# A change to a kernel

A Trainium2 kernel in raw Bass. Each change is traced through the code before it is run; then its result is given, and at the end why.

## The inputs

From the reference program:

~~~python
kernel_name = 'mk_early_fusion_d2_tok_img768_r4_3024fa'
~~~

The reference program's inputs, by name, type and shape:

~~~text
x: float32 [16, 3, 128, 128]
txt: float32 [16, 32, 192]
L0_tok_ln_weight: float32 [3840]
L0_tok_ln_bias: float32 [3840]
L0_tok_proj_weight: float32 [192, 3840]
L0_tok_proj_bias: float32 [192]
L0_attn_W_reduce: float32 [192, 96]
L0_attn_b_reduce: float32 [96]
L0_attn_W_qkv: float32 [96, 288]
L0_attn_b_qkv: float32 [288]
L0_attn_W_proj: float32 [96, 192]
L0_attn_b_proj: float32 [192]
L0_ffn_w_router: float32 [192, 8]
L0_ffn_wi: float32 [8, 192, 768]
L0_ffn_wo: float32 [8, 768, 192]
L1_attn_w_qkv: float32 [576, 192]
L1_attn_w_proj: float32 [192, 192]
L1_attn_b_proj: float32 [192]
L1_ffn_slot_params: float32 [192, 8, 4]
L1_ffn_scale: float32 []
L1_ffn_W_down: float32 [8, 192, 24]
L1_ffn_b_down: float32 [8, 24]
L1_ffn_W_up: float32 [8, 24, 192]
L1_ffn_b_up: float32 [8, 192]
~~~

## The kernel

This version passes the check below. Parts that the changes do not touch are left out, as marked.

~~~python
from contextlib import ExitStack
import concourse.bass as bass
from concourse import mybir
ALU = mybir.AluOpType
ACT = mybir.ActivationFunctionType
F32 = mybir.dt.float32
AX_X = mybir.AxisListType.X
B, C, IMG, PATCH = 16, 3, 128, 16
SIDE = IMG // PATCH
IMG_TOK = SIDE * SIDE
TXT_TOK = 32
N = IMG_TOK + TXT_TOK
D = 192
HD = D // 2
PAIRS = B // 2
PATCH_DIM = PATCH * PATCH * 5 * C
K_IN = C * PATCH * PATCH
K_HALO = C * 4 * PATCH
KT_IN = K_IN // 128
KT = KT_IN + 2
HALO2 = K_HALO - 128
W_TILES = 5 * KT_IN + 1
C1, HEADS0, HDIM0, SEGS = 96, 12, 8, 4
SEG = N // SEGS
GRP = 4
NGRP = HEADS0 // GRP
PADSEG = 32
SCALE0 = float(HDIM0) ** -0.5
E, F = 8, 768
S = 2 * N
CAP = int(2 * 1.25 * S / E)
PADCAP = 64
FT = F // 128
SLOTS = PAIRS * CAP
NS, PS_, HS = 8, 4, 24
NP = NS * PS_
LN_EPS = 1e-5
L1_EPS = 1e-12
L2_EPS = 1e-6
TINY = 1e-18
CONSTS = [("ident", 128), ("ones", 128), ("tri", 96), ("l1mask", 96), ("iota", CAP), ("vmask", 32),
# ... lines 42 to 46 left out
CONST_W = _at
def build(nc, xin, xhalo, txt, wtok, wtok2, lnw, lnb, tokbias, consts, wred, bred, wqkv0, bqkv0, wproj0, bproj0,
          wrouter, wi, wo, wq1, wkv1, wproj1, bproj1, slots, lscale, wdown, bdown, wup, bup, out):
    with ExitStack() as ctx:
        def sb(name, shape, dt=F32):
            return ctx.enter_context(nc.sbuf_tensor("sb_" + name, shape, dt))
        sems = {}
        def sem(name):
            if name not in sems:
                sems[name] = ctx.enter_context(nc.semaphore(name))
            return sems[name]
        PS = ctx.enter_context(nc.psum_tensor("banks", [128, 8, 512], F32))
        cst = sb("cst", [128, CONST_W])
        def const(name, rows=128):
            a, w = CONST_AT[name]
            return cst[0:rows, a:a + w]
# ... lines 63 to 73 left out
        w_eff = shared2[:, 2 * nx:2 * nx + KT * (D + 1)].rearrange("k (t n) -> k t n", t=KT)
# ... lines 75 to 107 left out
        logits_all = sb("logits", [N, B + 4, E])
        logits = logits_all[:, 4:]
        r_top = sb("r_top", [N, 6, B])
        r_e = sb("r_e", [N, 6, B, E])
        slot_of = sb("slot_of", [N, B, E])
        gate_of = sb("gate_of", [N, B, E])
# ... lines 114 to 116 left out
        comb = shared3[:, 0:4 * E * PADCAP].rearrange("t (q p e c) -> t q p e c", q=2, p=2, e=E)
# ... lines 118 to 156 left out
        def stand(eng):
            eng.sem_inc(sem("carried_" + ("ve" if eng is nc.vector else "pe")), 1)
        def flip(dst, src):
            rows = src.shape[0]
            return nc.tensor.transpose(dst, src, ident[0:rows, 0:rows])
        block = ctx.enter_context(nc.Block())
        @block.sync
        def _(sp):
            sp.dma_start(cst[:], consts).then_inc(sem("cst_in"), 16)
            sp.dma_start(ln_w[:], lnw).then_inc(sem("lnwb_in"), 16)
            sp.dma_start(ln_b[:], lnb).then_inc(sem("lnwb_in"), 16)
            sp.dma_start(tok_bias[:], tokbias.partition_broadcast(128)).then_inc(sem("tokbias_in"), 16)
            for c in range(3):
                a, b = c * 10, (c + 1) * 10 + (c == 2)
                sp.dma_start(w_tok[:, a:b], wtok[:, a:b]).then_inc(sem(f"wtok_in{c}"), 16)
            sp.dma_start(w_tok2[:], wtok2).then_inc(sem("wtok2_in"), 16)
            sp.dma_start(h[IMG_TOK:N], txt.rearrange("b t d -> t b d")).then_inc(sem("txt_in"), 16)
            for q in range(2):
                sp.dma_start(x_k[:, q, 0:KT - 1], xin[q]).then_inc(sem(f"x_in{q}"), 16)
                sp.dma_start(x_k[0:HALO2, q, KT - 1], xhalo[q]).then_inc(sem(f"x_in{q}"), 16)
            with sp.Fori(1, PAIRS // 2) as i:
                for q in range(2):
                    sp.wait_ge(sem("tok_ps"), i * 2 + (q - 1))
                    sp.dma_start(x_k[:, q, 0:KT - 1], xin[bass.ds(i * 2 + q, 1)]).then_inc(sem(f"x_in{q}"), 16)
                    sp.dma_start(x_k[0:HALO2, q, KT - 1], xhalo[bass.ds(i * 2 + q, 1)]).then_inc(sem(f"x_in{q}"), 16)
            n = 0
            for dst, src in [(w_red[:], wred), (b_red[:], bred), (w_qkv0[:], wqkv0), (b_qkv0[:], bqkv0),
                             (w_proj0[:], wproj0), (b_proj0[:], bproj0.partition_broadcast(N)),
                             (w_router[:], wrouter)]:
                sp.dma_start(dst, src).then_inc(sem("attn0_in"), 16)
            for dst, src in [(w_q1[:], wq1), (w_kv1[:], wkv1), (w_proj1[:], wproj1),
                             (b_proj1[:], bproj1.partition_broadcast(N)), (slot_raw[:], slots),
                             (l_scale[:], lscale.partition_broadcast(HD)), (w_down[:], wdown), (b_down[:], bdown),
                             (w_up[:], wup), (b_up[:], bup)]:
                sp.dma_start(dst, src).then_inc(sem("layer1_in"), 16)
            with sp.Fori(0, E // 2) as i:
                for q in range(2):
                    sp.wait_ge(sem("eo_ps"), i * 4 + 2 * q + 2)
                    sp.dma_start(wi_sl[:, q], wi[bass.ds(i * 2 + q, 1)]).then_inc(sem(f"wexp_in{q}"), 16)
                    sp.dma_start(wo_sl[:, q], wo[bass.ds(i * 2 + q, 1)]).then_inc(sem(f"wexp_in{q}"), 16)
            out_v = out.rearrange("b t d -> t b d")
            for b in range(0, B, 4):
                sp.wait_ge(sem("y_added"), b + 4)
                sp.dma_start(out_v[:, b:b + 4], h[:, b:b + 4]).then_inc(sem("stored"), 16)
            sp.wait_ge(sem("stored"), 16 * (B // 4))
        @block.gpsimd
        def _(gp):
            gp.memset(qT[:], 0.0).then_inc(sem("pads_zero"), 1)
            gp.memset(h_all[:, 0:4], 0.0).then_inc(sem("pads_zero"), 1)
            gp.memset(h_all[:, B + 4:B + 8], 0.0).then_inc(sem("pads_zero"), 1)
            gp.wait_ge(sem("w_eff"), KT)
            gp.wait_ge(sem("bias_row_ps"), 1)
            gp.memset(shared[:], 0.0).then_inc(sem("pads_zero"), 1)
            gp.wait_ge(sem("cst_in"), 16)
            gp.tensor_copy(w_eff[:, :, D], const("mult")).then_inc(sem("mult_ready"), 1)
            gp.wait_ge(sem("attn0_in"), 16 * 7)
            def keep_normalized(i):
                gp.wait_ge(sem("r_xn"), i * 4 + 4)
                gp.tensor_copy(xn2_all[:, bass.ds(i * 4, 4), :], xnr[:]).then_inc(sem("r_kept"), 1)
            with gp.Fori(0, B // 4) as i:
                gp.wait_ge(sem("a_xn"), i * 4 + 4)
                for p in range(4):
                    hp = h_all[:, bass.ds(i * 4 + (4 + p), 1), :]
                    gp.tensor_tensor(hp, hp, b_proj0[:].unsqueeze(1), ALU.add).then_inc(sem("h_biased"), 1)
                keep_normalized(i)
            keep_normalized(B // 4)
            with gp.Fori(0, PAIRS // 2) as i:
                for q in range(2):
                    gp.wait_ge(sem("disp_ps"), i * 4 + 2 * q + 2)
                    if q == 0:
                        gp.wait_ge(sem("r_kept"), B // 4 + 1)
                    gp.tensor_copy(x_disp[:, q], xn2[:, bass.ds(i * 4 + 2 * q, 2), :]).then_inc(sem("xdisp"), 1)
            gp.wait_ge(sem("layer1_in"), 16 * 10)
            gp.wait_ge(sem("xeT"), 2 * PAIRS + 4)
            gp.memset(shared3[:], 0.0).then_inc(sem("pads_zero"), 1)
            with gp.Fori(0, B // 4) as i:
                gp.wait_ge(sem("b_xn"), i * 4 + 4)
                for p in range(4):
                    hp = h[:, bass.ds(i * 4 + p, 1), :]
                    gp.tensor_tensor(hp, hp, b_proj1[:].unsqueeze(1), ALU.add).then_inc(sem("h_biased"), 1)
        @block.tensor
        def _(pe):
# ... lines 239 to 242 left out
            for t in range(W_TILES):
                if t % 10 == 0 and t < 30:
                    pe.wait_ge(sem(f"wtok_in{t // 10}"), 16)
                nc.tensor.matmul(PS[:, 0, 0:D], ln_b[:, t:t + 1].to_broadcast([128, 128]), w_tok[:, t],
                                 start=(t == 0), stop=False)
            pe.wait_ge(sem("wtok2_in"), 16)
            nc.tensor.matmul(PS[:, 0, 0:D], ln_b[0:HALO2, W_TILES:W_TILES + 1].to_broadcast([HALO2, 128]), w_tok2[:],
                             start=False, stop=True).then_inc(sem("bias_row_ps"), 1)
            pe.wait_ge(sem("w_eff"), KT)
            for t in range(KT):
                rows = 128 if t < KT - 1 else HALO2
                mm = nc.tensor.matmul(PS[:, 1, 0:D], ones[0:rows], w_eff[0:rows, t, 0:D], start=(t == 0), stop=(t == KT - 1))
            mm.then_inc(sem("col_sum_ps"), 1)
            pe.wait_ge(sem("mult_ready"), 1)
            with pe.Fori(0, PAIRS // 2) as i:
                for q in range(2):
                    pe.wait_ge(sem(f"x_in{q}"), i * 32 + 32)
                    pe.wait_ge(sem("tok_mid"), i * 2 + q + 1)
                    for t in range(KT):
                        rows = 128 if t < KT - 1 else HALO2
                        nc.tensor.matmul(PS[:, 2 + q, 0:D + 1], x_k[0:rows, q, t], w_eff[0:rows, t],
                                         start=(t == 0), stop=(t == KT - 1))
                    pe.wait_ge(sem("x_sq"), i * 2 + q + 1)
                    for t in range(KT):
                        rows = 128 if t < KT - 1 else HALO2
                        mm = nc.tensor.matmul(PS[:, 2 + q, 200:201], x_sq[0:rows, q, t], const("mult")[0:rows, t:t + 1],
                                              start=(t == 0), stop=(t == KT - 1))
                    mm.then_inc(sem("tok_ps"), 1)
            pe.wait_ge(sem("attn0_in"), 16 * 7)
            pe.wait_ge(sem("pads_zero"), 4)
            def route_products(i):
                for q in range(2):
                    pe.wait_ge(sem("r_xn"), i * 4 + 2 * q + 2)
                    if not isinstance(i, int):
                        pe.wait_ge(sem("a_vexp"), i * 4 + 2 * q + 2)
                    for p in range(2):
                        for kh in range(2):
                            mm = flip(PS[0:HD, 4 * q + 3, (kh * 2 + p) * N:(kh * 2 + p + 1) * N],
                                      xnr[:, 2 * q + p, kh * HD:(kh + 1) * HD])
                    mm.then_inc(sem("r_xnT_ps"), 1)
                for q in range(2):
                    pe.wait_ge(sem("r_xnT"), i * 2 + q + 1)
                    for p in range(2):
                        for kh in range(2):
                            mm = nc.tensor.matmul(PS[0:N, 4 * q + 3, 4 * N + p * E:4 * N + (p + 1) * E],
                                                  xnT[:, q, kh, p * N:(p + 1) * N], w_router[:, kh],
                                                  start=(kh == 0), stop=(kh == 1))
                    mm.then_inc(sem("r_logit_ps"), 1)
            with pe.Fori(0, B // 4) as i:
                for q in range(2):
                    pe.wait_ge(sem("a_xn"), i * 4 + 2 * q + 2)
                    for p in range(2):
                        for kh in range(2):
                            mm = flip(PS[0:HD, 4 * q, (kh * 2 + p) * N:(kh * 2 + p + 1) * N],
                                      xn[:, 2 * q + p, kh * HD:(kh + 1) * HD])
                    mm.then_inc(sem("a_xnT_ps"), 1)
                for q in range(2):
                    pe.wait_ge(sem("a_xnT"), i * 2 + q + 1)
                    for kh in range(2):
                        mm = nc.tensor.matmul(PS[0:C1, 4 * q + 1, 0:2 * N], w_red[:, kh], xnT[:, q, kh],
                                              start=(kh == 0), stop=(kh == 1))
                    mm.then_inc(sem("a_xr_ps"), 1)
                for q in range(2):
                    pe.wait_ge(sem("a_xrT"), i * 4 + 2 * q + 1)
                    for j in range(2):
                        mm = nc.tensor.matmul(PS[0:C1, 4 * q, j * 2 * N:(j + 1) * 2 * N], w_qkv0[:, j * C1:(j + 1) * C1],
                                              xrT[:, q], start=True, stop=True)
                    mm.then_inc(sem("a_qk_ps"), 1)
                for q in range(2):
                    pe.wait_ge(sem("a_xrT"), i * 4 + 2 * q + 2)
                    for p in range(2):
                        for s in range(SEGS):
                            mm = nc.tensor.matmul(PS[0:GRP * SEG, 4 * q + 2 + p, s * C1:(s + 1) * C1],
                                                  xr_rep[:, q, p * SEGS + s].rearrange("c r t -> c (r t)"),
                                                  w_qkv0[:, 2 * C1:3 * C1], start=True, stop=True)
                        mm.then_inc(sem("a_v_ps"), 1)
                for q in range(2):
                    pe.wait_ge(sem("a_qT"), i * 2 + q + 1)
                    pe.wait_ge(sem("a_kexp"), i * 2 + q + 1)
                    stand(pe)
                    for g in range(NGRP):
                        if g == 2:
# ... lines 325 to 348 left out
                                mm = nc.tensor.matmul(
                                    PS[g * 32:g * 32 + 32, 4 * q + 1, p * N + s * SEG:p * N + (s + 1) * SEG],
                                    v_exp[:, q, p, s, g * 32:g * 32 + 32], probT[:, q, p, g, s * PADSEG:s * PADSEG + SEG],
                                    start=True, stop=True)
                    mm.then_inc(sem("a_oT_ps"), 1)
                for q in range(2):
                    pe.wait_ge(sem("a_oT"), i * 2 + q + 1)
                    for p in range(2):
                        mm = nc.tensor.matmul(PS[0:N, 4 * q + 2, p * D:(p + 1) * D], oT[:, q, p * N:(p + 1) * N], w_proj0[:],
                                              start=True, stop=True)
                    mm.then_inc(sem("a_proj_ps"), 1)
            route_products(B // 4)
            pe.wait_ge(sem("r_choice"), 2)
            tri, one96 = const("tri", N), ones[0:N, 0:N]
            first, second = r_e[:, 2].rearrange("t (g p) e -> t p g e", p=2), r_e[:, 4].rearrange("t (g p) e -> t p g e", p=2)
            for k, p, terms in [(0, 0, [(tri, first[:, 0])]),
                                (0, 1, [(one96, first[:, 0]), (tri, first[:, 1])]),
                                (1, 0, [(one96, first[:, 0]), (one96, first[:, 1]), (tri, second[:, 0])]),
                                (1, 1, [(one96, first[:, 0]), (one96, first[:, 1]), (one96, second[:, 0]),
                                        (tri, second[:, 1])])]:
                dst = PS[0:N, 3, (k * 2 + p) * PAIRS * E:(k * 2 + p + 1) * PAIRS * E]
                for j, (lhs, rhs) in enumerate(terms):
                    mm = nc.tensor.matmul(dst, lhs, rhs, start=(j == 0), stop=(j == len(terms) - 1))
            mm.then_inc(sem("r_count_ps"), 1)
            with pe.Fori(0, PAIRS // 2) as i:
                for q in range(2):
                    pe.wait_ge(sem("xdisp"), i * 2 + q + 1)
                    pe.wait_ge(sem("onehot"), i * 4 + 2 * q + 2)
                    pe.wait_ge(sem("xeT"), i * 4 + 2 * q + 2)
                    for dh in range(2):
                        for p in range(2):
                            mm = nc.tensor.matmul(PS[0:HD, 4 + 2 * q + dh, 0:E * CAP],
                                                  x_disp[:, q, p, dh * HD:(dh + 1) * HD], onehot[:, q, p],
                                                  start=(p == 0), stop=(p == 1))
                        mm.then_inc(sem("disp_ps"), 1)
            pe.wait_ge(sem("xeT"), 2 * PAIRS + 4)
            with pe.Fori(0, E // 2) as i:
                for q in range(2):
                    pe.wait_ge(sem(f"wexp_in{q}"), i * 32 + 32)
                    for f in range(FT):
                        pe.wait_ge(sem("hidT"), i * 2 * FT + q * FT + f + 1)
                        for kh in range(2):
                            mm = nc.tensor.matmul(PS[:, f % 2, 0:SLOTS], wi_sl[:, q, kh, f * 128:(f + 1) * 128],
                                                  xeT[:, kh, bass.ds(i * 2 + q, 1)].rearrange("k e g c -> k (e g c)"),
                                                  start=(kh == 0), stop=(kh == 1))
                        mm.then_inc(sem("hid_ps"), 1)
                    for half in range(2):
                        pe.wait_ge(sem("e_out"), i * 8 + 4 * q + 2 * half + 2)
                        for gp_ in range(2):
                            for f in range(FT):
                                if half == 0 and gp_ == 0:
                                    pe.wait_ge(sem("hidT"), i * 2 * FT + q * FT + f + 3)
                                for z in range(2):
                                    g = half * 4 + gp_ * 2 + z
                                    mm = nc.tensor.matmul(PS[64 * z:64 * z + CAP, 2 + half, gp_ * D:(gp_ + 1) * D],
                                                          hidT[:, q, f, g * CAP:(g + 1) * CAP], wo_sl[:, q, f],
                                                          start=(f == 0), stop=(f == FT - 1), skip_group_check=True)
                        mm.then_inc(sem("eo_ps"), 1)
            pe.wait_ge(sem("e_out"), 4 * E + 4)
            pe.wait_ge(sem("layer1_in"), 16 * 10)
            def turn_comb(i):
                for q in range(2):
                    for p in range(2):
                        pe.wait_ge(sem("comb"), i * 4 + 2 * q + p + 1)
                        for ep in range(E // 2):
                            mm = flip(PS[:, 4 * q + p, ep * N:(ep + 1) * N],
                                      comb[:, q, p, 2 * ep:2 * ep + 2].rearrange("t e c -> t (e c)"))
                        mm.then_inc(sem("combT_ps"), 1)
            def combine(i):
                for q in range(2):
                    for p in range(2):
                        pe.wait_ge(sem("combT"), i * 4 + 2 * q + p + 1)
                        for ep in range(E // 2):
                            mm = nc.tensor.matmul(PS[0:N, 4 * q + 2, p * D:(p + 1) * D], combT[:, q, p, ep],
                                                  e_out[:, bass.ds(i * 2 + q, 1), ep].rearrange("s g d -> s (g d)"),
                                                  start=(ep == 0), stop=(ep == E // 2 - 1))
                    mm.then_inc(sem("moe_ps"), 1)
# ... lines 426 to 478 left out
            LAST = B // 4 - 1
# ... lines 480 to 560 left out
        def _(act):
            def rsqrt_seed(var, tmp, dst, eps, done):
                nc.scalar.activation(tmp, var, ACT.Ln, bias=eps).then_inc(sem("act_ln"), 1)
                act.wait_ge(sem("act_ln"), done)
                return nc.scalar.activation(dst, tmp, ACT.Exp, scale=-0.5)
# ... lines 566 to 579 left out
            act.wait_ge(sem("attn0_in"), 16 * 7)
            act.wait_ge(sem("pads_zero"), 4)
            def norm_seed(i):
                act.wait_ge(sem("a_mv"), i * 4 + 4)
                rsqrt_seed(mv[:, :, 1], rs_tmp[0:N, 0], rs_tmp[0:N, 1], eps[0:N],
                           i * 2 + LN0 + 1).then_inc(sem("a_seed"), 1)
            def route_seed(i):
                act.wait_ge(sem("r_mv"), i * 4 + 4)
                rsqrt_seed(mv[:, :, 1], rs_tmp[0:N, 0], rs_tmp[0:N, 1], eps[0:N],
                           i * 2 + LN0 + 2).then_inc(sem("r_seed"), 1)
            def route_drain(i):
                for q in range(2):
                    act.wait_ge(sem("r_xnT_ps"), i * 2 + q + 1)
                    nc.scalar.copy(xnT[:, q].rearrange("k a t -> k (a t)"), PS[0:HD, 4 * q + 3, 0:4 * N]
                                   ).then_inc(sem("r_xnT"), 1)
                for q in range(2):
                    act.wait_ge(sem("r_logit_ps"), i * 2 + q + 1)
                    nc.scalar.copy(logits_all[:, bass.ds(i * 4 + 2 * q, 2), :],
                                   PS[0:N, 4 * q + 3, 4 * N:4 * N + 2 * E].rearrange("t (p e) -> t p e", p=2)
                                   ).then_inc(sem("r_logit"), 1)
            norm_seed(0)
            with act.Fori(0, B // 4) as i:
                for q in range(2):
                    act.wait_ge(sem("a_xnT_ps"), i * 2 + q + 1)
                    nc.scalar.copy(xnT[:, q].rearrange("k a t -> k (a t)"), PS[0:HD, 4 * q, 0:4 * N]).then_inc(sem("a_xnT"), 1)
                route_seed(i)
                for q in range(2):
                    act.wait_ge(sem("a_xr_ps"), i * 2 + q + 1)
                    nc.scalar.activation(xrT[:, q], PS[0:C1, 4 * q + 1, 0:2 * N], ACT.Identity, bias=b_red[:]
                                         ).then_inc(sem("a_xrT"), 1)
                    nc.scalar.activation(xr_rep[:, q], PS[0:C1, 4 * q + 1, 0:2 * N].rearrange("c (a t) -> c a t", t=SEG)
                                         .unsqueeze(2).to_broadcast([C1, 2 * SEGS, GRP, SEG]), ACT.Identity, bias=b_red[:]
                                         ).then_inc(sem("a_xrT"), 1)
                for q in range(2):
                    act.wait_ge(sem("a_kexp"), i * 2 + q + 1)
                    nc.scalar.activation(qT[:, q, :, :, 0:SEG],
                                         PS[0:C1, 4 * q, 0:2 * N].rearrange("c (p s t) -> c p s t", p=2, s=SEGS),
                                         ACT.Identity, bias=b_qkv0[:, 0:1]).then_inc(sem("a_qT"), 1)
                for q in range(2):
                    act.wait_ge(sem("a_sub"), i * 2 + q + 1)
                    nc.scalar.activation(prob[:, q], prob[:, q], ACT.Exp, scale=SCALE0).then_inc(sem("a_exp"), 1)
                route_drain(i)
                norm_seed(i + 1)
                for q in range(2):
                    for p in range(2):
                        act.wait_ge(sem("a_probT_ps"), i * 4 + 2 * q + p + 1)
                        nc.scalar.copy(probT[:, q, p].rearrange("k g t -> k (g t)"),
                                       PS[0:GRP * SEG, 4 * q + (0 if p else 3), 0:NGRP * 128]).then_inc(sem("a_probT"), 1)
                for q in range(2):
                    act.wait_ge(sem("a_oT_ps"), i * 2 + q + 1)
                    nc.scalar.activation(oT[:, q], PS[0:C1, 4 * q + 1, 0:2 * N], ACT.Identity, bias=b_qkv0[:, 2:3]
                                         ).then_inc(sem("a_oT"), 1)
            route_seed(B // 4)
            route_drain(B // 4)
            LN1 = LN0 + 2 * (B // 4) + 3
            act.wait_ge(sem("r_shift"), 1)
            nc.scalar.activation(r_e[:, 1], r_e[:, 0], ACT.Exp).then_inc(sem("r_exp"), 1)
            with act.Fori(0, PAIRS // 2) as i:
                for q in range(2):
                    for dh in range(2):
                        act.wait_ge(sem("disp_ps"), i * 4 + 2 * q + dh + 5)
                        nc.scalar.copy(xeT[:, dh, :, bass.ds(i * 2 + q, 1)].rearrange("k e g c -> k e (g c)"),
                                       PS[0:HD, 4 + 2 * q + dh, 0:E * CAP].rearrange("k (e c) -> k e c", e=E)
                                       ).then_inc(sem("xeT"), 1)
            act.wait_ge(sem("slot_ss"), 1)
# ... lines 645 to 652 left out
            def drain_comb(i):
                for q in range(2):
                    for p in range(2):
                        act.wait_ge(sem("combT_ps"), i * 4 + 2 * q + p + 1)
                        nc.scalar.copy(combT[:, q, p].rearrange("s e t -> s (e t)"), PS[:, 4 * q + p, 0:E // 2 * N]
                                       ).then_inc(sem("combT"), 1)
            def linear_seed(i):
                act.wait_ge(sem("b_mv"), i * 4 + 4)
                rsqrt_seed(mv[:, :, 1], rs_tmp[0:N, 0], rs_tmp[0:N, 1], eps[0:N], i + LN1 + 1).then_inc(sem("b_seed"), 1)
            def drain_inputs(i):
                for q in range(2):
                    act.wait_ge(sem("b_xnT_ps"), i * 2 + q + 1)
                    nc.scalar.copy(xnT[:, q].rearrange("k a t -> k (a t)"), PS[0:HD, 4 * q + 3, 0:4 * N]
                                   ).then_inc(sem("b_xnT"), 1)
            def drain_keys(i):
                for q in range(2):
                    for p in range(2):
                        act.wait_ge(sem("b_kv"), i * 4 + 2 * q + p + 1)
                        nc.scalar.activation(abs_k[:, q, p], PS[0:N, 4 * q + p, 0:D], ACT.Abs).then_inc(sem("b_absk"), 1)
                    act.wait_ge(sem("b_q_ps"), i * 2 + q + 1)
                    nc.scalar.copy(q1T[:, q].rearrange("k a t -> k (a t)"), PS[0:HD, 4 * q + 2, 0:4 * N]).then_inc(sem("b_q1T"), 1)
            def drain_outputs(i):
                for q in range(2):
                    act.wait_ge(sem("b_oT_ps"), i * 2 + q + 1)
                    nc.scalar.copy(o1T[:, q].rearrange("k p a t -> k (p a t)"), PS[0:HD, 4 * q, 0:4 * N]
                                   ).then_inc(sem("b_o1T"), 1)
            def soft_seed(j):
                act.wait_ge(sem("s_var"), 2 * j + 2)
                rsqrt_seed(soft_st[:, 0:2], soft_st[:, 2:4], soft_st[:, 4:6], 0.0, LN2 + j + 1).then_inc(sem("s_seed"), 1)
            def soft_drain(j):
                act.wait_ge(sem("s_dsp_ps"), j + 1)
                if j > 0:
                    act.wait_ge(sem("s_xt_ps"), j)
                nc.scalar.copy(dsp[:], PS[0:N, 5, 0:128]).then_inc(sem("s_dsp"), 1)
                act.wait_ge(sem("s_cmbT_ps"), j + 1)
                nc.scalar.copy(cmbT[:, j], PS[:, 6, 0:N]).then_inc(sem("s_cmbT"), 1)
                act.wait_ge(sem("s_xt_ps"), j + 1)
                nc.scalar.copy(x_tT[:, :, j * 128:(j + 1) * 128], PS[0:HD, 7, 0:256].rearrange("k (a s) -> k a s", a=2)
                               ).then_inc(sem("s_xtT"), 1)
            LAST = B // 4 - 1
# ... lines 693 to 726 left out
        def _(ve):
            def refine(var, eps, seed, t, dst, base, per, i, k):
                def tick(ins, j):
                    ins.then_inc(sem("dve_newton"), 1)
                    ve.wait_ge(sem("dve_newton"), i * (4 * per) + (base + 4 * k + j))
                tick(ve.scalar_tensor_tensor(t[0], var, eps, seed, ALU.add, ALU.mult), 1)
                tick(ve.tensor_tensor(t[1], t[0], seed, ALU.mult), 2)
                tick(ve.tensor_scalar(t[2], t[1], -0.5, 1.5, ALU.mult, ALU.add), 3)
                tick(ve.tensor_tensor(dst, t[2], seed, ALU.mult), 4)
# ... lines 736 to 741 left out
            for t in range(KT - 1):
                shifts = range(5 * t, 5 * t + 5) if t < KT_IN else range(5 * t, 5 * t + 1)
                for k in shifts:
# ... lines 745 to 752 left out
                    if k == shifts[-1]:
                        ins.then_inc(sem("w_eff"), 1)
                    else:
                        ins.then_inc(sem("fold"), 1)
                        n += 1
            ve.wait_ge(sem("wtok2_in"), 16)
            ve.tensor_scalar(w_eff[0:HALO2, KT - 1, 0:D], w_tok2[:], ln_w[0:HALO2, W_TILES:W_TILES + 1], None,
                             ALU.mult).then_inc(sem("w_eff"), 1)
            ve.wait_ge(sem("bias_row_ps"), 1)
            ve.wait_ge(sem("tokbias_in"), 16)
# ... lines 763 to 768 left out
            with ve.Fori(0, PAIRS // 2) as i:
                for q in range(2):
# ... lines 771 to 783 left out
                    for p in range(2):
                        rows = slice(p * IMG_TOK, (p + 1) * IMG_TOK)
                        ve.scalar_tensor_tensor(h[0:IMG_TOK, bass.ds(i * 4 + 2 * q + p, 1), :].rearrange("t b d -> t (b d)"),
                                                tok_mid[rows], st[rows, 9:10], bias_row[rows], ALU.mult, ALU.add
                                                ).then_inc(sem("h_tok"), 1)
            NW0 = 4 * PAIRS
            def moments(i, np_, name, base, per, at=4):
                stand(ve)
                for p in range(np_):
                    ve.bn_stats(stat6[:, p], h_all[:, bass.ds(i * np_ + (at + p), 1), :].rearrange("t b d -> t (b d)")
                                ).then_inc(sem("stat6"), 1)
                for p in range(np_):
                    ve.wait_ge(sem("stat6"), i * per + (base + p + 1))
                    stand(ve)
                    ve.bn_aggr(mv[:, p], stat6[:, p]).then_inc(sem(name + "_mv"), 1)
            def normalize(i, np_, name, dst, scale, at=4):
                for p in range(np_):
                    ve.tensor_scalar(dst[:, p], h_all[:, bass.ds(i * np_ + (at + p), 1), :].rearrange("t b d -> t (b d)"),
                                     mv[:, p, 0:1], scale[0:N, p:p + 1], ALU.subtract, ALU.mult).then_inc(sem(name), 1)
            tmp4 = [rs_tmp[0:N, 2], rs_tmp[0:N, 3], rs_tmp[0:N, 4]]
            ve.wait_ge(sem("txt_in"), 16)
            ve.wait_ge(sem("h_tok"), B)
            ve.wait_ge(sem("attn0_in"), 16 * 7)
            hm = const("headmask", C1).unsqueeze(2).to_broadcast([C1, GRP, 2 * N])
            vm = const("vmask", GRP * SEG)
            every_key = [128, NGRP, 2 * GRP, SEG]
            def norm_rest(i):
                ve.wait_ge(sem("a_seed"), i + 1)
                refine(mv[:, :, 1], LN_EPS, rs_tmp[0:N, 1], tmp4, rs[0:N], NW0, 2, i, 0)
                normalize(i, 4, "a_xn", xn, rs)
            def route_norm(i):
                moments(i, 4, "r", 4, 8, at=0)
                ve.wait_ge(sem("r_seed"), i + 1)
                refine(mv[:, :, 1], LN_EPS, rs_tmp[0:N, 1], tmp4, rs[0:N], NW0, 2, i, 1)
                normalize(i, 4, "r_xn", xnr, rs, at=0)
            ve.wait_ge(sem("pads_zero"), 4)
            moments(0, 4, "a", 0, 8)
            norm_rest(0)
            with ve.Fori(0, B // 4) as i:
                route_norm(i)
                for q in range(2):
                    ve.wait_ge(sem("a_qk_ps"), i * 2 + q + 1)
                    ve.scalar_tensor_tensor(k_exp[:, q], PS[0:C1, 4 * q, 2 * N:4 * N].unsqueeze(1).to_broadcast([C1, GRP, 2 * N]),
                                            b_qkv0[:, 1:2], hm, ALU.add, ALU.mult).then_inc(sem("a_kexp"), 1)
                for q in range(2):
                    for p in range(2):
                        ve.wait_ge(sem("a_v_ps"), i * 4 + 2 * q + p + 1)
                        ve.tensor_tensor(v_exp[:, q, p].rearrange("k s (g c) -> k (s g) c", g=NGRP),
                                         PS[0:GRP * SEG, 4 * q + 2 + p, 0:SEGS * C1].rearrange("k (a c) -> k a c", c=32),
                                         vm.unsqueeze(1).to_broadcast([GRP * SEG, SEGS * NGRP, 32]), ALU.mult
                                         ).then_inc(sem("a_vexp"), 1)
                for q in range(2):
                    s_ps = PS[:, 4 * q:4 * q + NGRP, 0:2 * GRP * SEG].rearrange("q g (h k) -> q g h k", k=SEG)
                    pr = prob[:, q].rearrange("q g p (h k) -> q g (p h) k", k=SEG)
                    ve.wait_ge(sem("a_s_ps"), i * 2 + q + 1)
                    ve.tensor_reduce(smax[:, q], s_ps, AX_X, ALU.max).then_inc(sem("a_max"), 1)
                    ve.wait_ge(sem("a_max"), i * 2 + q + 1)
                    ve.tensor_tensor(pr, s_ps, smax[:, q].unsqueeze(3).to_broadcast(every_key), ALU.subtract
                                     ).then_inc(sem("a_sub"), 1)
                moments(i + 1, 4, "a", 0, 8)
                for q in range(2):
                    pr = prob[:, q].rearrange("q g p (h k) -> q g (p h) k", k=SEG)
# ... lines 846 to 849 left out
                    ve.wait_ge(sem("a_sum"), i * 4 + 2 * q + 2)
                    ve.tensor_tensor(pr, pr, ssum[:, q].unsqueeze(3).to_broadcast(every_key), ALU.mult
                                     ).then_inc(sem("a_prob"), 1)
                ve.wait_ge(sem("a_xnT_ps"), i * 2 + 2)
                norm_rest(i + 1)
                for q in range(2):
                    ve.wait_ge(sem("a_proj_ps"), i * 2 + q + 1)
                    ve.wait_ge(sem("h_biased"), i * 4 + 4)
                    hp = h[:, bass.ds(i * 4 + 2 * q, 2), :]
                    ve.tensor_tensor(hp, hp, PS[0:N, 4 * q + 2, 0:2 * D].rearrange("t (p d) -> t p d", p=2), ALU.add
                                     ).then_inc(sem("a_h"), 1)
                ve.wait_ge(sem("r_kept"), i + 1)
                ve.wait_ge(sem("r_xnT_ps"), i * 2 + 2)
                ve.wait_ge(sem("a_h"), i * 2 + 2)
            route_norm(B // 4)
            NW1 = NW0 + 8 * (B // 4) + 12
            def wide(x):
                return x.unsqueeze(2).to_broadcast([N, B, E])
            step = [0]
            def then(ins):
                step[0] += 1
                ins.then_inc(sem("r_step"), 1)
                ve.wait_ge(sem("r_step"), step[0])
            rev = const("rev", N).unsqueeze(1).to_broadcast([N, B, E])
            ve.wait_ge(sem("r_logit"), PAIRS + 2)
            then(ve.tensor_reduce(r_top[:, 0], logits[:], AX_X, ALU.max))
            ve.tensor_tensor(r_e[:, 0], logits[:], wide(r_top[:, 0]), ALU.subtract).then_inc(sem("r_shift"), 1)
            def pick(src, best, tmp, dst):
                then(ve.tensor_tensor(tmp, src, wide(best), ALU.is_equal))
                then(ve.tensor_tensor(tmp, tmp, rev, ALU.mult))
                then(ve.tensor_reduce(r_top[:, 1], tmp, AX_X, ALU.max))
                return ve.tensor_tensor(dst, tmp, wide(r_top[:, 1]), ALU.is_equal)
            then(pick(logits[:], r_top[:, 0], r_e[:, 5], r_e[:, 2]))
            then(ve.scalar_tensor_tensor(r_e[:, 3], r_e[:, 2], -3e38, logits[:], ALU.mult, ALU.add))
            then(ve.tensor_reduce(r_top[:, 2], r_e[:, 3], AX_X, ALU.max))
            pick(r_e[:, 3], r_top[:, 2], r_e[:, 5], r_e[:, 4]).then_inc(sem("r_choice"), 2)
            ve.wait_ge(sem("r_choice"), 2)
            ve.wait_ge(sem("r_exp"), 1)
            then(ve.tensor_reduce(r_top[:, 3], r_e[:, 1], AX_X, ALU.add))
            then(ve.reciprocal(r_top[:, 4], r_top[:, 3]))
            then(ve.tensor_tensor(r_e[:, 0], r_e[:, 1], wide(r_top[:, 4]), ALU.mult))
            then(ve.tensor_tensor(r_e[:, 5], r_e[:, 2], r_e[:, 4], ALU.add))
            then(ve.tensor_tensor(gate_of[:], r_e[:, 0], r_e[:, 5], ALU.mult))
            ve.wait_ge(sem("r_count_ps"), 1)
            count = PS[0:N, 3, 0:4 * PAIRS * E].rearrange("t (k p g e) -> t k g p e", k=2, p=2, g=PAIRS)
            four = lambda x: x.rearrange("t (g p) e -> t g p e", p=2)
            then(ve.tensor_tensor(four(r_e[:, 0]), four(r_e[:, 2]), count[:, 0], ALU.mult))
            then(ve.tensor_tensor(four(r_e[:, 1]), four(r_e[:, 4]), count[:, 1], ALU.mult))
            then(ve.scalar_tensor_tensor(slot_of[:], r_e[:, 0], -1.0, r_e[:, 1], ALU.add, ALU.add))
            iota = const("iota", N).unsqueeze(1).to_broadcast([N, E, CAP])
            def place(b):
                return slot_of[:, bass.ds(b, 1), :].rearrange("t b e -> t (b e)").unsqueeze(2).to_broadcast([N, E, CAP])
            with ve.Fori(0, PAIRS // 2) as i:
                for q in range(2):
                    ve.wait_ge(sem("disp_ps"), i * 4 + 2 * q + 2)
                    for p in range(2):
                        ve.tensor_tensor(onehot[:, q, p].rearrange("t (e c) -> t e c", e=E), iota,
                                         place(i * 4 + (2 * q + p)), ALU.is_equal).then_inc(sem("onehot"), 1)
            ve.wait_ge(sem("layer1_in"), 16 * 10)
            ve.tensor_tensor(slot_sq[:], slot_raw[:], slot_raw[:], ALU.mult).then_inc(sem("slot_step"), 1)
# ... lines 910 to 917 left out
            ve.wait_ge(sem("slot_step"), 3)
            ve.tensor_scalar(slot_s[:, 1], slot_s[:, 5], L2_EPS, None, ALU.add).then_inc(sem("slot_step"), 1)
            ve.wait_ge(sem("slot_step"), 4)
            ve.reciprocal(slot_s[:, 2], slot_s[:, 1]).then_inc(sem("slot_step"), 1)
            ve.wait_ge(sem("slot_step"), 5)
            ve.tensor_scalar(slot_s[:, 5], slot_s[:, 2], l_scale[:], None, ALU.mult).then_inc(sem("slot_step"), 1)
            ve.wait_ge(sem("slot_step"), 6)
            for a in range(2):
                ve.tensor_tensor(slot_n[:, a].rearrange("k (n s) -> k n s", n=NS),
                                 slot_raw[:, a].rearrange("k (n s) -> k n s", n=NS),
                                 slot_s[:, 5, a * PS_:(a + 1) * PS_].unsqueeze(1).to_broadcast([HD, NS, PS_]), ALU.mult
                                 ).then_inc(sem("slot_n"), 1)
            ve.wait_ge(sem("pads_zero"), 4)
            with ve.Fori(0, E // 2) as i:
                for q in range(2):
                    for half in range(2):
                        ve.wait_ge(sem("eo_ps"), i * 4 + 2 * q + half + 5)
                        for z in range(2):
                            ve.tensor_copy(
                                e_out[64 * q:64 * q + CAP, half * 4 + z:half * 4 + z + 3:2, bass.ds(i, 1)].rearrange("s g e d -> s g (e d)"),
                                PS[64 * z:64 * z + CAP, 2 + half, 0:2 * D].rearrange("s (g d) -> s g d", g=2)
                            ).then_inc(sem("e_out"), 1)
            ve.wait_ge(sem("layer1_in"), 16 * 10)
            l1m = const("l1mask", HD)
            ve.wait_ge(sem("pads_zero"), 5)
            def build_comb(i):
                for q in range(2):
                    for p in range(2):
                        cm = comb[:, q, p, :, 0:CAP]
                        b = i * 4 + (2 * q + p)
                        ve.tensor_tensor(cm, iota, place(b), ALU.is_equal).then_inc(sem("comb_hot"), 1)
                        ve.wait_ge(sem("comb_hot"), i * 4 + 2 * q + p + 1)
                        g = gate_of[:, bass.ds(b, 1), :].rearrange("t b e -> t (b e)").unsqueeze(2).to_broadcast([N, E, CAP])
                        ve.tensor_tensor(cm, cm, g, ALU.mult).then_inc(sem("comb"), 1)
            def add_combined(i):
                for q in range(2):
                    ve.wait_ge(sem("moe_ps"), i * 2 + q + 1)
                    hp = h[:, bass.ds(i * 4 + 2 * q, 2), :]
                    ve.tensor_tensor(hp, hp, PS[0:N, 4 * q + 2, 0:2 * D].rearrange("t (p d) -> t p d", p=2), ALU.add
                                     ).then_inc(sem("moe_h"), 1)
                ve.wait_ge(sem("moe_h"), i * 2 + 2)
                moments(i, 4, "b", 2 * B + 8, 4)
                ve.wait_ge(sem("b_seed"), i + 1)
                refine(mv[:, :, 1], LN_EPS, rs_tmp[0:N, 1], tmp4, rs[0:N], NW1, 1, i, 0)
                normalize(i, 4, "b_xn", xn, rs)
            def linear_middle(i):
# ... lines 964 to 990 left out
            def add_projected(i):
                for q in range(2):
                    ve.wait_ge(sem("b_proj_ps"), i * 2 + q + 1)
                    ve.wait_ge(sem("h_biased"), i * 4 + (B + 4))
                    hp = h[:, bass.ds(i * 4 + 2 * q, 2), :]
                    ve.tensor_tensor(hp, hp, PS[0:N, 4 * q + 1, 0:2 * D].rearrange("t (p d) -> t p d", p=2), ALU.add
                                     ).then_inc(sem("b_h"), 1)
            def soft_rows(j):
                ve.wait_ge(sem("b_h"), 2 * j + 4)
                moments(j, 4, "s", 3 * B + 8, 4)
                ve.wait_ge(sem("s_mv"), j * 4 + 4)
                ve.tensor_scalar(soft_st[:, 0], mv[:, :, 1], LN_EPS, None, ALU.add).then_inc(sem("s_var"), 1)
# ... lines 1003 to 1007 left out
                def tick(ins, k):
                    ins.then_inc(sem("s_scale"), 1)
                    ve.wait_ge(sem("s_scale"), j * 5 + k)
# ... lines 1011 to 1016 left out
            def soft_weights(j):
# ... lines 1018 to 1021 left out
                if j > 0:
                    ve.wait_ge(sem("s_cmbT_ps"), j)
                ve.tensor_tensor(cmb[:], log, c_st[:, 0].unsqueeze(2).to_broadcast([N, 4, NP]), ALU.subtract
                                 ).then_inc(sem("s_csub"), 1)
                ve.wait_ge(sem("s_logT_ps"), j + 1)
                ve.tensor_reduce(d_st[:, 0:1], PS[:, 4, 0:N], AX_X, ALU.max, negate=True).then_inc(sem("s_dmax"), 1)
                ve.wait_ge(sem("s_dexp"), j + 1)
                ve.reciprocal(d_st[:, 2:3], d_st[:, 1:2]).then_inc(sem("s_soft"), 1)
                ve.wait_ge(sem("s_soft"), j * 4 + 2)
                ve.tensor_scalar(dspT[:], dspT[:], d_st[:, 2:3], None, ALU.mult).then_inc(sem("s_dspT"), 1)
                ve.wait_ge(sem("s_cexp"), j + 1)
                ve.tensor_reduce(c_st[:, 1], cmb[:], AX_X, ALU.add).then_inc(sem("s_soft"), 1)
                ve.wait_ge(sem("s_soft"), j * 4 + 3)
                ve.reciprocal(c_st[:, 2], c_st[:, 1]).then_inc(sem("s_soft"), 1)
                ve.wait_ge(sem("s_soft"), j * 4 + 4)
                ve.tensor_tensor(cmb[:], cmb[:], c_st[:, 2].unsqueeze(2).to_broadcast([N, 4, NP]), ALU.mult
                                 ).then_inc(sem("s_cmb"), 1)
            LAST = B // 4 - 1
            NW2 = NW1 + 4 * (B // 4)
            build_comb(0)
            add_combined(0)
            with ve.Fori(0, LAST) as i:
                ve.wait_ge(sem("combT_ps"), i * 4 + 4)
                build_comb(i + 1)
                linear_middle(i)
                add_combined(i + 1)
                add_projected(i)
            soft_rows(0)
            linear_middle(LAST)
            soft_rows(1)
            add_projected(LAST)
            soft_rows(2)
            soft_weights(0)
            soft_rows(3)
            for j in range(1, 4):
                soft_weights(j)
            upm = const("upmask", HD)
            for mh in range(2):
                ve.wait_ge(sem("s_gelu"), mh + 1)
                m = upm[:, mh * NS:(mh + 1) * NS].unsqueeze(2).to_broadcast([HD, NS, PS_]).unsqueeze(1)
                hv = hidS[:, mh].rearrange("k (b n s) -> k b n s", b=B, n=NS)
                for n in range(NS):
# ... lines 1064 to 1072 left out
def constants():
# ... lines 1074 to 1080 left out
    c["iota"] = np.tile(np.arange(CAP), (128, 1))
    c["vmask"] = (r[:GRP * SEG, None] // SEG == r[None, :32] // HDIM0)
    c["upmask"] = np.concatenate([(r[:HD, None] // HS + mh * 4 == r[None, :NS]) for mh in range(2)], axis=1)
    c["rev"] = np.tile(E - np.arange(E), (128, 1))
# ... lines 1085 to 1087 left out
    m[:KT_IN] = np.tile((1 + inner[:, None] + inner[None, :]).reshape(-1), C).reshape(KT_IN, 128)
# ... lines 1089 to 1096 left out
def halo(t):
    import numpy as np
    return np.concatenate([t[..., 1:-1, 0], t[..., 1:-1, -1], t[..., 0, 1:-1], t[..., -1, 1:-1]], axis=-1)
def kernel(**inputs):
# ... lines 1101 to 1104 left out
    P = PATCH
# ... lines 1106 to 1114 left out
    def fold(t):
        t = t.reshape(-1, P, P, 5, C).transpose(3, 4, 1, 2, 0)
        win = np.zeros((5, C, P + 2, P + 2, t.shape[-1]), np.float32)
        for s, (dy, dx) in enumerate([(0, 0), (0, -1), (0, 1), (-1, 0), (1, 0)]):
            win[s, :, 1 + dy:1 + dy + P, 1 + dx:1 + dx + P] = t[s]
        inn = win[:, :, 1:-1, 1:-1].reshape(5, KT_IN, 128, -1).transpose(2, 1, 0, 3).reshape(128, 5 * KT_IN, -1)
        ring = [win[1][:, 1:-1, 0], win[2][:, 1:-1, -1], win[3][:, 0, 1:-1], win[4][:, -1, 1:-1]]
        ring = np.stack(ring, 1).reshape(K_HALO, -1)
        return np.concatenate([inn, ring[:128, None]], 1), ring[128:]
    wtok, wtok2 = fold(v["L0_tok_proj_weight"])
    def columns(t):
        a, b = fold(t[None])
        out = np.zeros((128, W_TILES + 1), np.float32)
        out[:, :W_TILES] = a[..., 0]
        out[:HALO2, W_TILES] = b[:, 0]
        return out
    def halves(w):
        return w.reshape(2, HD, -1).transpose(1, 0, 2)
    wqkv1 = v["L1_attn_w_qkv"].T
    arrays = {
# ... lines 1135 to 1148 left out
        "bup": np.tile(np.repeat(v["L1_ffn_b_up"], PS_, axis=0), (4, 1)),
# ... lines 1150 to 1152 left out
    for name, a in arrays.items():
        a = np.ascontiguousarray(a)
        feeds[f"in_{name}"] = a
        args[name] = nc.dram_tensor(f"in_{name}", a.shape, F32, kind="ExternalInput").ap()
    args["out"] = nc.dram_tensor("out_0", (B, N, D), F32, kind="ExternalOutput").ap()
# ... lines 1158 to 1161 left out
~~~

## The check

Each version is built for the chip and then run in the instruction-level simulator with its race detector on. The run must end, and the outputs must be finite and agree with the reference within bounds. A version can fail by a data race, a semaphore race, a deadlock, NaN or inf, wrong values, a read of memory that it has not written, or a refusal by the build. The simulator fills memory that was never written with NaN and refuses most reads of bytes that still belong to an earlier tile.

## Change 1, to the kernel above

~~~diff
--- before.py
+++ after.py
@@ -201,14 +201,14 @@
             sp.wait_ge(sem("stored"), 16 * (B // 4))
         @block.gpsimd
         def _(gp):
+            gp.wait_ge(sem("cst_in"), 16)
+            gp.tensor_copy(w_eff[:, :, D], const("mult")).then_inc(sem("mult_ready"), 1)
             gp.memset(qT[:], 0.0).then_inc(sem("pads_zero"), 1)
             gp.memset(h_all[:, 0:4], 0.0).then_inc(sem("pads_zero"), 1)
             gp.memset(h_all[:, B + 4:B + 8], 0.0).then_inc(sem("pads_zero"), 1)
             gp.wait_ge(sem("w_eff"), KT)
             gp.wait_ge(sem("bias_row_ps"), 1)
             gp.memset(shared[:], 0.0).then_inc(sem("pads_zero"), 1)
-            gp.wait_ge(sem("cst_in"), 16)
-            gp.tensor_copy(w_eff[:, :, D], const("mult")).then_inc(sem("mult_ready"), 1)
             gp.wait_ge(sem("attn0_in"), 16 * 7)
             def keep_normalized(i):
                 gp.wait_ge(sem("r_xn"), i * 4 + 4)
@@ -303,13 +303,14 @@
                                               start=(kh == 0), stop=(kh == 1))
                     mm.then_inc(sem("a_xr_ps"), 1)
                 for q in range(2):
-                    pe.wait_ge(sem("a_xrT"), i * 4 + 2 * q + 1)
+                    pe.wait_ge(sem("a_xrT"), i * 4 + q + 1)
                     for j in range(2):
                         mm = nc.tensor.matmul(PS[0:C1, 4 * q, j * 2 * N:(j + 1) * 2 * N], w_qkv0[:, j * C1:(j + 1) * C1],
                                               xrT[:, q], start=True, stop=True)
                     mm.then_inc(sem("a_qk_ps"), 1)
-                for q in range(2):
-                    pe.wait_ge(sem("a_xrT"), i * 4 + 2 * q + 2)
+                pe.wait_ge(sem("r_mv"), i * 4 + 4)
+                for q in range(2):
+                    pe.wait_ge(sem("a_xrT"), i * 4 + q + 3)
                     for p in range(2):
                         for s in range(SEGS):
                             mm = nc.tensor.matmul(PS[0:GRP * SEG, 4 * q + 2 + p, s * C1:(s + 1) * C1],
@@ -358,7 +359,7 @@
                                               start=True, stop=True)
                     mm.then_inc(sem("a_proj_ps"), 1)
             route_products(B // 4)
-            pe.wait_ge(sem("r_choice"), 2)
+            pe.wait_ge(sem("r_first"), 1)
             tri, one96 = const("tri", N), ones[0:N, 0:N]
             first, second = r_e[:, 2].rearrange("t (g p) e -> t p g e", p=2), r_e[:, 4].rearrange("t (g p) e -> t p g e", p=2)
             for k, p, terms in [(0, 0, [(tri, first[:, 0])]),
@@ -368,6 +369,8 @@
                                         (tri, second[:, 1])])]:
                 dst = PS[0:N, 3, (k * 2 + p) * PAIRS * E:(k * 2 + p + 1) * PAIRS * E]
                 for j, (lhs, rhs) in enumerate(terms):
+                    if (k, p, j) == (1, 0, 2):
+                        pe.wait_ge(sem("r_choice"), 2)
                     mm = nc.tensor.matmul(dst, lhs, rhs, start=(j == 0), stop=(j == len(terms) - 1))
             mm.then_inc(sem("r_count_ps"), 1)
             with pe.Fori(0, PAIRS // 2) as i:
@@ -602,14 +605,15 @@
                 for q in range(2):
                     act.wait_ge(sem("a_xnT_ps"), i * 2 + q + 1)
                     nc.scalar.copy(xnT[:, q].rearrange("k a t -> k (a t)"), PS[0:HD, 4 * q, 0:4 * N]).then_inc(sem("a_xnT"), 1)
-                route_seed(i)
                 for q in range(2):
                     act.wait_ge(sem("a_xr_ps"), i * 2 + q + 1)
                     nc.scalar.activation(xrT[:, q], PS[0:C1, 4 * q + 1, 0:2 * N], ACT.Identity, bias=b_red[:]
                                          ).then_inc(sem("a_xrT"), 1)
+                for q in range(2):
                     nc.scalar.activation(xr_rep[:, q], PS[0:C1, 4 * q + 1, 0:2 * N].rearrange("c (a t) -> c a t", t=SEG)
                                          .unsqueeze(2).to_broadcast([C1, 2 * SEGS, GRP, SEG]), ACT.Identity, bias=b_red[:]
                                          ).then_inc(sem("a_xrT"), 1)
+                route_seed(i)
                 for q in range(2):
                     act.wait_ge(sem("a_kexp"), i * 2 + q + 1)
                     nc.scalar.activation(qT[:, q, :, :, 0:SEG],
@@ -811,8 +815,9 @@
                 ve.wait_ge(sem("a_seed"), i + 1)
                 refine(mv[:, :, 1], LN_EPS, rs_tmp[0:N, 1], tmp4, rs[0:N], NW0, 2, i, 0)
                 normalize(i, 4, "a_xn", xn, rs)
+            def route_moments(i):
+                moments(i, 4, "r", 4, 8, at=0)
             def route_norm(i):
-                moments(i, 4, "r", 4, 8, at=0)
                 ve.wait_ge(sem("r_seed"), i + 1)
                 refine(mv[:, :, 1], LN_EPS, rs_tmp[0:N, 1], tmp4, rs[0:N], NW0, 2, i, 1)
                 normalize(i, 4, "r_xn", xnr, rs, at=0)
@@ -820,11 +825,12 @@
             moments(0, 4, "a", 0, 8)
             norm_rest(0)
             with ve.Fori(0, B // 4) as i:
-                route_norm(i)
+                route_moments(i)
                 for q in range(2):
                     ve.wait_ge(sem("a_qk_ps"), i * 2 + q + 1)
                     ve.scalar_tensor_tensor(k_exp[:, q], PS[0:C1, 4 * q, 2 * N:4 * N].unsqueeze(1).to_broadcast([C1, GRP, 2 * N]),
                                             b_qkv0[:, 1:2], hm, ALU.add, ALU.mult).then_inc(sem("a_kexp"), 1)
+                route_norm(i)
                 for q in range(2):
                     for p in range(2):
                         ve.wait_ge(sem("a_v_ps"), i * 4 + 2 * q + p + 1)
@@ -861,6 +867,7 @@
                 ve.wait_ge(sem("r_kept"), i + 1)
                 ve.wait_ge(sem("r_xnT_ps"), i * 2 + 2)
                 ve.wait_ge(sem("a_h"), i * 2 + 2)
+            route_moments(B // 4)
             route_norm(B // 4)
             NW1 = NW0 + 8 * (B // 4) + 12
             def wide(x):
@@ -879,7 +886,8 @@
                 then(ve.tensor_tensor(tmp, tmp, rev, ALU.mult))
                 then(ve.tensor_reduce(r_top[:, 1], tmp, AX_X, ALU.max))
                 return ve.tensor_tensor(dst, tmp, wide(r_top[:, 1]), ALU.is_equal)
-            then(pick(logits[:], r_top[:, 0], r_e[:, 5], r_e[:, 2]))
+            pick(logits[:], r_top[:, 0], r_e[:, 5], r_e[:, 2]).then_inc(sem("r_first"), 1)
+            ve.wait_ge(sem("r_first"), 1)
             then(ve.scalar_tensor_tensor(r_e[:, 3], r_e[:, 2], -3e38, logits[:], ALU.mult, ALU.add))
             then(ve.tensor_reduce(r_top[:, 2], r_e[:, 3], AX_X, ALU.max))
             pick(r_e[:, 3], r_top[:, 2], r_e[:, 5], r_e[:, 4]).then_inc(sem("r_choice"), 2)
@@ -927,6 +935,17 @@
                                  slot_raw[:, a].rearrange("k (n s) -> k n s", n=NS),
                                  slot_s[:, 5, a * PS_:(a + 1) * PS_].unsqueeze(1).to_broadcast([HD, NS, PS_]), ALU.mult
                                  ).then_inc(sem("slot_n"), 1)
+            ve.wait_ge(sem("pads_zero"), 5)
+            def build_comb(i):
+                for q in range(2):
+                    for p in range(2):
+                        cm = comb[:, q, p, :, 0:CAP]
+                        b = i * 4 + (2 * q + p)
+                        ve.tensor_tensor(cm, iota, place(b), ALU.is_equal).then_inc(sem("comb_hot"), 1)
+                        ve.wait_ge(sem("comb_hot"), i * 4 + 2 * q + p + 1)
+                        g = gate_of[:, bass.ds(b, 1), :].rearrange("t b e -> t (b e)").unsqueeze(2).to_broadcast([N, E, CAP])
+                        ve.tensor_tensor(cm, cm, g, ALU.mult).then_inc(sem("comb"), 1)
+            build_comb(0)
             ve.wait_ge(sem("pads_zero"), 4)
             with ve.Fori(0, E // 2) as i:
                 for q in range(2):
@@ -940,15 +959,6 @@
             ve.wait_ge(sem("layer1_in"), 16 * 10)
             l1m = const("l1mask", HD)
             ve.wait_ge(sem("pads_zero"), 5)
-            def build_comb(i):
-                for q in range(2):
-                    for p in range(2):
-                        cm = comb[:, q, p, :, 0:CAP]
-                        b = i * 4 + (2 * q + p)
-                        ve.tensor_tensor(cm, iota, place(b), ALU.is_equal).then_inc(sem("comb_hot"), 1)
-                        ve.wait_ge(sem("comb_hot"), i * 4 + 2 * q + p + 1)
-                        g = gate_of[:, bass.ds(b, 1), :].rearrange("t b e -> t (b e)").unsqueeze(2).to_broadcast([N, E, CAP])
-                        ve.tensor_tensor(cm, cm, g, ALU.mult).then_inc(sem("comb"), 1)
             def add_combined(i):
                 for q in range(2):
                     ve.wait_ge(sem("moe_ps"), i * 2 + q + 1)
@@ -1038,7 +1048,6 @@
                                  ).then_inc(sem("s_cmb"), 1)
             LAST = B // 4 - 1
             NW2 = NW1 + 4 * (B // 4)
-            build_comb(0)
             add_combined(0)
             with ve.Fori(0, LAST) as i:
                 ve.wait_ge(sem("combT_ps"), i * 4 + 4)
~~~

### Trace

1. The diff, in order.
- gpsimd: the copy of `const("mult")` into `w_eff[:, :, D]`, with its `cst_in` wait and `mult_ready` increment, moves ahead of four memsets and the `w_eff`/`bias_row_ps` waits.
- tensor: the `a_xrT` waits become `i*4+q+1` and `i*4+q+3`, and a wait on `r_mv` is added before the v products (banks 2, 3, 6, 7).
- tensor: the count products (bank 3) start at `r_first`, with `r_choice` before term (1,0,2).
- scalar: both `xrT` activations, then both `xr_rep`, then `route_seed(i)`.
- vector: `route_norm` is split, with `k_exp` between the parts; a second `route_moments` follows the loop.
- vector: the first `pick` increments `r_first` instead of `r_step`.
- vector: `build_comb` and `build_comb(0)` move ahead of the `e_out` loop, with `pads_zero >= 5` before them.

2. Does the early mult copy touch bytes that others write? `w_eff` is `KT` = 8 tiles of `D + 1` columns, and the copy writes column 192 of each. The printed vector write is `w_eff[0:HALO2, KT - 1, 0:D]`, columns 0 to 191. The fold writes are left out. The column-sum products read `0:D`. The source is covered by `cst_in >= 16`. The reader of column D waits for `mult_ready`, and the tensor queue has already waited for `w_eff >= KT`. Column D is written in all 128 rows before its read. Bytes are disjoint on the printed lines.

3. What did `mult_ready` carry before? It stood behind `gp.memset(shared[:])`, so the token products, `tok_ps` and everything after them followed that memset. Now the memset can run beside the token phase. Printed users of later buffers wait for `pads_zero >= 4`: tensor before the attention loop, scalar after `attn0_in`, vector before `moments(0, ...)`. The layout of `shared`, and the token-phase lines writing `tok_mid` and `x_sq`, are left out. An alias of `tok_mid` or `x_sq` inside `shared` would be a race, but no printed line shows one. `w_eff` lies in `shared2`. This stays a residual risk.

4. `a_xrT` counts. Trip 0: `xrT` q0 gives 1, q1 gives 2, `xr_rep` q0 gives 3, q1 gives 4. The qk waits are 1 and 2, the v waits 3 and 4. Trip 2: increments 9 to 12, waits 9, 10, 11, 12. Trip 3: 13 to 16, matching. The Trainium skill's TensorE page says ScalarE's queue is strict FIFO, so each count names one activation.

5. Can bank 4q+1 be overwritten while `xr_rep` still reads it? The qk products write bank 4q, whose `xnT` copies are done, as the xr products waited for `a_xnT`. The next visible writers of 4q+1 are the scores or oT, behind `a_qT`, which scalar issues after both `xr_rep`. The second `xr_rep` needs no wait of its own because `a_xr_ps` for q1 was waited for just before. That closes bank 4q+1.

6. Which order did `route_seed` ahead of `xrT` give? It waited for `r_mv >= i*4+4`, hence for vector having passed `a_h >= i*2+2` of the trip before. Vector reads bank 4q+2 in that `a_h` add, and the v products overwrite it. Now `pe.wait_ge(sem("r_mv"), i * 4 + 4)` stands before them. Trip 1 waits for 8: vector issues those moments after `a_h >= 2`. Trip 3 waits for 16, after `a_h >= 6`. Trip 0 waits for 4, after the token phase's reads of banks 2 and 3. The qk products no longer wait for it, but bank 4q was last read by scalar's `probT` and `xnT` copies, both already ordered. Closed by the added wait.

7. A cycle in the attention loop? Vector issues route moments (r_mv 4), then waits for `a_qk_ps`. Tensor needs only `a_xrT` 1 and 2, which scalar gives before `route_seed`. Scalar's seed needs `r_mv` 4, already issued. Vector writes `k_exp`, then waits for `r_seed`; scalar gives that before waiting for `a_kexp`. No wait points backwards. The `act_ln` order stays norm 2i+LN0+1, route 2i+LN0+2. Newton ticks and `stat6` also keep their order: a, r, a, r.

8. `mv`, `rs_tmp` and `xnr` across the split: only `k_exp` lies between the moments and refine. Scalar reads `mv` after `r_mv`, and vector reads the seed after `r_seed`. The old `xnr` readers were drained at the end of the previous trip by `r_kept` and `r_xnT_ps`. After the loop, `route_moments(B // 4)` uses h group 3, completed by `a_h >= 8`.

9. Count products. `first` is `r_e[:, 2]`, finished at `r_first`. Terms (0,0,0), (0,1,0), (0,1,1), (1,0,0), (1,0,1) read only `first`; (1,0,2) is the first to read `second` and waits for `r_choice >= 2`. Meanwhile vector writes `r_e[:, 3]`, `[:, 5]` and `[:, 4]`, none of them read yet. Bank 3 was drained by scalar's logits copy, and `r_first` follows `r_logit`. Groups open one after another, so clearing written-bits hurts no open sum. The `r_step` counter is generated by `then`, so dropping one increment shifts target and value together. Vector itself waits for `r_first` before reading `r_e[:, 2]`.

10. Can `build_comb(0)` deadlock? It needs the fifth `pads_zero`, which needs `layer1_in` and `xeT >= 20`. That is 16 drains plus a starting 4, the same total the tensor queue waits for. Scalar's drains need `disp_ps`; dispatch needs `onehot` (vector's earlier loop) and `xdisp` (gpsimd). None needs the later `e_out` copies. The layer1 DMAs are issued before sp's expert loop. Vector is merely delayed.

11. Are comb's bytes safe through the expert phase? The memset of `shared3` was never ordered against vector's `e_out` copies, which wait only for `pads_zero >= 4`, so a printed overlap there would already collide. Comb's pad columns 60 to 63 interleave its data and stay zero until the turn. Expert buffers' placement is left out, scalar's lines too. `slot_of` and `gate_of` are own buffers, finished through `then`; `iota` and `place` are defined above. `comb_hot` counts stay 1 to 4 for trip 0, and tensor reads after `comb`. Later builds still wait for `combT_ps`. The two vector operations on `cm` keep their wait.

12. Weighing. The new score-phase, routing and comb orders all close on printed waits. The riskiest new access is the v products' write into bank 4q+2 after the vector add, closed by the added `r_mv` wait. What remains is the memset of `shared` running beside the token phase, a data race only if an unseen alias exists. The forecast is that the version runs to its end with right values.

Verdict before the run: it passes the check (chance of passing: 82 in 100).

### Result

The version passed the check.

## Why change 1 passed

A near version failed with a data race:

~~~text
PsumBankConflict: PSUM bank conflict (core 0): PE WRITE(banks) and the earlier DVE READ(banks) both use PSUM bank 2, partitions 0-31, and nothing orders them: the earlier instruction is DVE instruction #189 and engine PE is only synchronized with DVE instructions through #188.
Prior Instruction I-2411 : DVE TensorTensor out=[dt.float32@sb_h_set:R[DVE_tmp_2416][[4608, 96], [1, 384]]] in=[dt.float32@sb_h_set:R[DVE_tmp_2416][[4608, 96], [1, 384]], dt.float32@banks_set+1024:[[4096, 96], [1, 384]]] op=AluOpType.add  update:S[a_h]++1
[cut]
~~~

From that version to this one:

~~~diff
--- before.py
+++ after.py
@@ -309,4 +309,5 @@
                                               xrT[:, q], start=True, stop=True)
                     mm.then_inc(sem("a_qk_ps"), 1)
+                pe.wait_ge(sem("r_mv"), i * 4 + 4)
                 for q in range(2):
                     pe.wait_ge(sem("a_xrT"), i * 4 + q + 3)
~~~

The tightest place is PSUM bank 2 between trips. Vector's `a_h` add reads `PS[0:N, 4 * q + 2, 0:2 * D]`; the next trip's v products write bank `4 * q + 2 + p`.

Before the change, scalar called `route_seed(i)`, which waits for `r_mv`, ahead of the `xrT` activations. Tensor's `a_xrT` wait therefore carried the vector order. Moving `route_seed(i)` behind `xr_rep` removes that chain.

The added `pe.wait_ge(sem("r_mv"), i * 4 + 4)` restores it. Vector issues those moments only after `ve.wait_ge(sem("a_h"), i * 2 + 2)` closes the previous trip: trip 1 waits for 8 and follows `a_h >= 2`.

The near version lacks exactly this line. Its message names a PE write against I-2411, the TensorTensor add that updates `a_h`, at bank 2. "Only synchronized with DVE instructions through #188" fits the `a_xn` wait: the last normalize of `norm_rest(i + 1)` is likely #188, and the q=0 add is #189. The PE instruction is cut off; the v product is likely.

The rule, from the message and the Trainium skill's PSUM page, is that two engines on the same bank and quadrant must be ordered. That page reports a collision error and wrong data on trn2. The near version on a chip: not run.

The trace in hindsight. The forecast was right. Step 6 decided it: it found that the moved `route_seed` had carried the vector order, and closed the gap with the added `r_mv` wait, the only line by which the near version differs. Its counts hold: trip 1 waits for 8 after `a_h >= 2`, trip 3 for 16 after `a_h >= 6`. Steps 2, 3 and 11 rested partly on left-out lines: the fold writes, the layout of `shared`, and the expert buffers. The pass settles those doubts for this simulator run only; a chip run is not run.

To carry over. When a wait-carrying call on one engine moves behind the increments that another engine waits for, list the cross-engine orders those increments carried. Check each PSUM bank reused in the next loop trip for a wait that still covers its last reader.
